# A change to a kernel

A Trainium2 kernel in raw Bass. Each change is traced through the code before it is run; then its result is given, and at the end why.

## The inputs

From the reference program:

~~~python
kernel_name = 'mk_prb_d2_jaxref_r8_58c9eb'
~~~

The reference program's inputs, by name, type and shape:

~~~text
L0_attn_hidden_states: float32 [2, 1024, 128]
L0_attn_q_w: float32 [768, 128]
L0_attn_k_w: float32 [768, 128]
L0_attn_v_w: float32 [192, 128]
L0_attn_a_w: float32 [6, 128]
L0_attn_b_w: float32 [6, 128]
L0_attn_g_w: float32 [192, 128]
L0_attn_o_w: float32 [128, 192]
L0_attn_conv_q_w: float32 [768, 4]
L0_attn_conv_k_w: float32 [768, 4]
L0_attn_conv_v_w: float32 [192, 4]
L0_attn_A_log: float32 [6]
L0_attn_dt_bias: float32 [6]
L0_attn_norm_weight: float32 [192]
L0_ffn_Wqkv: float32 [6, 128, 3072]
L0_ffn_q_scale: float32 [6, 64]
L0_ffn_k_scale: float32 [6, 64]
L0_ffn_Wo: float32 [6, 1024, 128]
L0_ffn_ln_g: float32 [6, 128]
L0_ffn_ln_b: float32 [6, 128]
L0_ffn_W1: float32 [6, 128, 682]
L0_ffn_b1: float32 [6, 682]
L0_ffn_W2: float32 [6, 341, 128]
L0_ffn_b2: float32 [6, 128]
L1_attn_Wq: float32 [128, 128]
L1_attn_bq: float32 [128]
L1_attn_Wk: float32 [128, 128]
L1_attn_bk: float32 [128]
L1_attn_Wv: float32 [128, 128]
L1_attn_bv: float32 [128]
L1_attn_Wo: float32 [128, 128]
L1_attn_bo: float32 [128]
L1_ffn_col_emb: float32 [16, 128]
L1_ffn_gate_w1: float32 [128, 64]
L1_ffn_gate_b1: float32 [64]
L1_ffn_gate_w2: float32 [64, 16]
L1_ffn_gate_b2: float32 [16]
L1_ffn_W_cols: float32 [16, 128, 32]
L1_ffn_b_cols: float32 [16, 32]
L1_ffn_proj_w: float32 [512, 128]
L1_ffn_proj_b: float32 [128]
L1_ffn_ln_g: float32 [128]
L1_ffn_ln_b: float32 [128]
~~~

## The kernel

This version passes the check below. Parts that the changes do not touch are left out, as marked.

~~~python
from contextlib import ExitStack
import numpy as np
import concourse.bass as bass
from concourse import mybir
F32 = mybir.dt.float32
BF16 = mybir.dt.bfloat16
I32 = mybir.dt.int32
ALU = mybir.AluOpType
ACT = mybir.ActivationFunctionType
AX = mybir.AxisListType.X
P = 128
BATCH, SEQ, D = 2, 1024, 128
# ... lines 13 to 18 left out
    def sb(name, shape, dt=F32):
        return ctx.enter_context(nc.sbuf_tensor(name, shape, dt))
# ... lines 21 to 32 left out
def rsqrt(eng, y, x, tmp, low, shift, done, n, tick):
    def step(ins, k):
        ins.then_inc(done, 1)
        eng.wait_ge(done, n + k)
        eng.sem_inc(tick, 1)
# ... lines 38 to 44 left out
        last = eng.tensor_tensor(y, tmp, y, ALU.mult)
# ... lines 46 to 48 left out
def normalise(nc, x, xn, xnT, ident, tag):
    GT = 4
    with ExitStack() as ctx:
        sb, ps, sem = buffers(nc, ctx)
# ... lines 53 to 61 left out
        def _(dve):
# ... lines 63 to 68 left out
            for g in range(NT // GT):
                s = slice(GT * g, GT * g + GT)
                dve.tensor_tensor(xn[:, s, :], x[:, s, :], mv[:, s, 0:1].to_broadcast([P, GT, D]), ALU.subtract).then_inc(centred, 1)
            dve.wait_ge(rs_rdy, RSQRT_STEPS)
            for g in range(NT // GT):
                s = slice(GT * g, GT * g + GT)
                dve.wait_ge(centred, g + 1)
                dve.tensor_tensor(xn[:, s, :], xn[:, s, :],
                                  rstd[:, s].rearrange("p (t o) -> p t o", o=1).to_broadcast([P, GT, D]), ALU.mult).then_inc(xn_rdy, 1)
# ... lines 78 to 96 left out
def gated_delta(nc, x, xn, ident, identb, dram):
    with ExitStack() as ctx:
        sb, ps, sem = buffers(nc, ctx)
# ... lines 100 to 106 left out
        cleared = sem("cleared")
        with ExitStack() as first:
            xnT = first.enter_context(nc.sbuf_tensor("xnT", [P, BATCH, KCONV - 1 + SEQ], F32))
            with nc.Block() as block:
                @block.vector
                def _(dve):
                    dve.memset(xnT[:, :, 0:KCONV - 1], 0.0)
                    dve.memset(vT[:], 0.0).then_inc(cleared, 1)
                    dve.wait_ge(cleared, 1)
            normalise(nc, x, xn, lambda t, n: xnT[:, t // TB, KCONV - 1 + P * (t % TB):KCONV - 1 + P * (t % TB + n)], ident, "n0")
            delta_inputs(nc, ident, xnT, kqT[:, 1], kqT[:, 0], vT, gate, (beta, logdecay), rinv, decay, dram)
        delta_chunks(nc, x[:].rearrange("p t d -> p (t d)"), ident, identb, kqT, vT, gate, beta, logdecay, rinv, decay, dram)
        delta_outputs(nc, x, ident, gate, dram)
GH, HK, HV, KCONV = 6, 128, 32, 4
KD, VD = GH * HK, GH * HV
# ... lines 122 to 127 stand in the diff
def delta_inputs(nc, ident, xnT, qT, kT, vT, gate, beta, rinv, decay, dram):
    beta, logdecay = beta
    with ExitStack() as ctx:
        sb, ps, sem = buffers(nc, ctx)
        w_qkv = sb("d_w_qkv", [P, 2 * KD + VD])
# ... lines 133 to 152 left out
        sums = norms[1]
        w_ld = sem("d_w_ld")
        init = sem("d_init")
# ... lines 156 to 176 left out
        def convolved(f, b):
            if f < GH:
                return qT[:, f, bass.ds(b * SEQ, SEQ)]
            if f < 2 * GH:
                return kT[:, f - GH, bass.ds(b * SEQ, SEQ)]
            return vT[0:rows(f), f - 2 * GH, bass.ds(b * SEQ, SEQ)]
        block = ctx.enter_context(nc.Block())
        @block.sync
        def _(sp):
            for dst, src in ((w_qkv[:], dram["d_w_qkv"]), (w_abg[:], dram["d_w_abg"]), (w_conv[:], dram["d_w_conv"]),
                             (dt_bias[:], dram["d_dt_bias"].broadcast_to([P, GH])),
                             (a_log[:], dram["d_a_log"].broadcast_to([P, GH])), (tri[:], dram["d_tri"])):
                sp.dma_start(dst, src).then_inc(w_ld, 16)
        @block.tensor
        def _(pe):
            pe.wait_ge(w_ld, 96)
            pe.wait_ge(init, 1)
            with pe.Fori(0, BATCH) as b:
                for f in range(NBLK):
# ... lines 196 to 198 left out
                    pe.sem_inc(tick["pe"], 1)
# ... lines 200 to 204 left out
                    if f >= 2:
# ... lines 206 to 209 left out
                        pe.sem_inc(tick["pe"], 1)
# ... lines 211 to 233 left out
        def _(act):
            act.wait_ge(init, 1)
            act.wait_ge(w_ld, 96)
            with act.Fori(0, BATCH) as b:
# ... lines 238 to 245 left out
                for f in range(NBLK):
# ... lines 247 to 251 left out
                    act.sem_inc(tick["act"], 1)
                    act.activation(convolved(f, b), conv[f % 2][0:m, :], ACT.Silu).then_inc(silu_rdy, 1)
                    if f < 2 * GH:
                        act.wait_ge(silu_rdy, i + 3)
                        act.wait_ge(norm_done, b * 2 * GH + f + 1)
                        act.sem_inc(tick["act"], 1)
                        act.activation(sqd[f % 2][:], convolved(f, b), ACT.Square).then_inc(sqd_rdy, 1)
                act.wait_ge(norm_done, b * 2 * GH + 2 * GH + 2)
                act.sem_inc(tick["act"], 1)
# ... lines 261 to 275 left out
            act.activation(decay[:].rearrange("p a t h -> p (a t h)"), sums[:, 0:3 * SMALL], ACT.Exp).then_inc(act_step, 1)
            act.wait_ge(act_step, 4)
        @block.vector
        def _(dve):
            dve.memset(unit[:], 0.0).then_inc(unit_rdy, 1)
            dve.wait_ge(unit_rdy, 1)
            dve.memset(unit[:, 2 * GH - 1:2 * GH], 1.0).then_inc(init, 1)
            dve.sem_inc(conv_rdy, 2)
            dve.sem_inc(silu_rdy, 2)
            dve.sem_inc(norm_done, 2)
            dve.sem_inc(norm_rdy, 1)
            dve.wait_ge(w_ld, 96)
            with dve.Fori(0, BATCH) as b:
                for f in range(NBLK):
# ... lines 290 to 293 left out
                    for j in range(KCONV - 1):
# ... lines 295 to 297 left out
                        dve.sem_inc(tick["dve"], 1)
# ... lines 299 to 304 left out
            def step(ins):
                nonlocal steps
                steps += 1
                ins.then_inc(gate_step, 1)
                dve.wait_ge(gate_step, steps)
            def over(row):
                return row[:].rearrange("p (o h) -> p o h", o=1).to_broadcast([P, NT, GH])
            dve.wait_ge(z_rdy, NT)
            step(dve.tensor_scalar(beta[:], zab[:, :, GH:2 * GH], -EXP_MAX, None, ALU.max))
            step(dve.tensor_tensor(za[:], zab[:, :, 0:GH], over(dt_bias), ALU.add))
# ... lines 315 to 326 left out
            step(dve.scalar_tensor_tensor(logdecay[:], pl[:], -1.0, over(a_log), ALU.mult, ALU.mult))
# ... lines 328 to 336 left out
            pool.wait_ge(rinv_step, RSQRT_STEPS)
            pool.tensor_scalar(rinv[:, 0:GH, :], rinv[:, 0:GH, :], float(HK) ** -0.5, None, ALU.mult).then_inc(rinv_rdy, 1)
            pool.wait_ge(rinv_rdy, 1)
def delta_chunks(nc, spare, ident, identb, kqT, vT, gate, beta, logdecay, rinv, decay, dram):
    with ExitStack() as ctx:
# ... lines 342 to 359 stand in the diff
        kn = carved(0, GH, P)
        bv = [carved(GH * P + VD * i, GH, HV) for i in range(2)]
        out = [carved(GH * P + VD * (2 + i), GH, HV) for i in range(2)]
        rhs = carved(GH * P + VD * 4, GH, HV)
        xs = carved(GH * P + VD * 5, GH, HV)
        xd = sb("c_xd", [P, GH, HV])
        u_ps = [ps(f"c_ups{a}", [P, 512]) for a in range(2)]
        w_ps = [ps(f"c_wps{a}", [P, 512]) for a in range(2)]
# ... lines 368 to 381 stand in the diff
        def has(m):
            return 0 <= m < UNITS
        def place(m):
            return m % BATCH, m % BATCH * TB + m // BATCH
        def tokens(m):
            b, t = place(m)
            return slice(P * t, P * t + P)
        def half(a):
            return slice(HALF * a, HALF * a + HALF)
        def heads(bank, n=P, k=HALF, at=0):
            return bank[:, at:at + k * n].rearrange("p (h t) -> p h t", h=k)
        def columns(x, l, odd):
            lead = " ".join("abc"[:len(x.shape) - 1])
            x = x.rearrange(f"{lead} (n e s) -> {lead} n e s", e=2, s=1 << l)
            return x[..., odd, :]
        def blocked(x, l):
# ... lines 398 to 431 stand in the diff
            def decays(m, a):
# ... lines 433 to 449 stand in the diff
                    h = 2 * p + k
# ... lines 451 to 492 stand in the diff
                    if l < LAST:
                        mm = pe.matmul(w[:, k, :], invT[m % 2][:, h, :], u[:, h, :], start=True, stop=True, skip_group_check=True)
                    else:
                        mm = pe.matmul(w[0:P // 2, k, :], u[P // 2:P, h, :], invT[m % 2][P // 2:P, h, P // 2:P], start=True, stop=True,
                                       skip_group_check=True)
                mm.then_inc(w_done, 1)
            def from_state(m, p):
                b = place(m)[0]
                if p == 0 and m >= 1:
                    pe.wait_ge(s_rdy, m)
                    pe.wait_ge(o_rdy, m)
                for h in (2 * p, 2 * p + 1):
                    for a in range(2):
                        mm = pe.matmul(s_ps[:, VD * a + HV * h:VD * a + HV * h + HV], kqT[:, a, h, tokens(m)], state[b][:, h, :],
                                       start=True, stop=True, skip_group_check=True)
                mm.then_inc(po_done, 1)
            def solve(m, a):
                pe.wait_ge(r_rdy, m + 1)
                pe.wait_ge(ttf_rdy, 2 * m + a + 1)
                for h in range(HALF * a, HALF * a + HALF):
                    mm = pe.matmul(s_ps[:, HV * h:HV * h + HV], invT[m % 2][:, h, :], rhs[:, h, :], start=True, stop=True,
                                   skip_group_check=True)
                mm.then_inc(x_done, 1)
            def to_state(m, p):
                pe.wait_ge(x_rdy, m + 1)
# ... lines 518 to 572 stand in the diff
                rows = slice(0, P) if l < LAST else slice(P // 2, P)
                act.wait_ge(u_done, at_level(m, l, a))
# ... lines 575 to 580 stand in the diff
                if m >= 1:
                    act.wait_ge(od_done, PAIRS * m)
                act.activation(kn[:, half(a), :], heads(g_ps), ACT.Copy).then_inc(kn_rdy, 1)
            def decay_factors(m, a):
                act.wait_ge(gam_done, 2 * m + a + 1)
# ... lines 586 to 606 stand in the diff
                t = place(m)[1]
                po = s_ps[:, 0:2 * VD].rearrange("p (a h v) -> p a h v", a=2, h=GH)
                dve.wait_ge(po_done, PAIRS * m + PAIRS)
                if m >= 2:
                    dve.wait_ge(out_rdy, m - 1)
                dve.tensor_tensor(out[m % 2], po[:, 1], per_head(decay[:, 0], m, HV), ALU.mult)
                if m >= 1:
                    dve.wait_ge(x_done, 2 * m)
                dve.wait_ge(bv_rdy, m + 1)
                for h in range(GH):
                    last = dve.scalar_tensor_tensor(rhs[:, h, :], po[:, 0, h, :], minus[:, t, h:h + 1], bv[m % 2][:, h, :], ALU.mult, ALU.add)
                last.then_inc(r_rdy, 1)
            def solution(m):
                x = heads(s_ps, HV, GH)
                dve.wait_ge(x_done, 2 * m + 2)
                if m >= 1:
                    dve.wait_ge(od_done, PAIRS * m)
                dve.tensor_copy(xs, x)
                dve.tensor_tensor(xd[:], x, per_head(fade, m, HV), ALU.mult).then_inc(x_rdy, 1)
            def advance(m):
                b = place(m)[0]
                dve.wait_ge(od_done, PAIRS * m + PAIRS)
                dve.wait_ge(s_dec, m + 1)
                dve.wait_ge(r_rdy, m + 1)
                dve.tensor_tensor(state[b][:], heads(s_ps, HV, GH, VD), state[b][:], ALU.add).then_inc(s_rdy, 1)
                dve.tensor_tensor(out[m % 2], heads(s_ps, HV, GH), out[m % 2], ALU.add).then_inc(o_rdy, 1)
            def take_values(m):
                dve.wait_ge(v_done, m + 1)
                if m >= 2:
                    dve.wait_ge(r_rdy, m - 1)
                dve.tensor_tensor(bv[m % 2], heads(g_ps, HV, GH), per_head(unnorm, m, HV), ALU.mult).then_inc(bv_rdy, 1)
# ... lines 638 to 653 stand in the diff
                if l < LAST:
                    part = columns(inv[m % 2][:, half(a), :], l, 0)
                    dve.tensor_tensor(part, part, blocked(w, l), ALU.subtract).then_inc(t_rdy, 1)
                else:
# ... lines 658 to 663 stand in the diff
            last.then_inc(init, 1)
            dve.tensor_scalar(minus[:], decay[:, 0], -1.0, None, ALU.mult)
            dve.reciprocal(unnorm[:], r_k).then_inc(small_rdy, 1)
            dve.wait_ge(small_rdy, 2)
            dve.tensor_tensor(gain[:], gain[:], r_k, ALU.mult).then_inc(small_rdy, 1)
# ... lines 669 to 698 stand in the diff
            def over(mask):
                return mask.rearrange("p (o t) -> p o t", o=1).to_broadcast([P, GH, P])
            def sums(m):
                if m >= 1:
                    pool.wait_ge(gam_done, 2 * m)
                pool.tensor_tensor(m1[:], over(tri[:, 0, :]), per_head(logdecay, m, P), ALU.mult).then_inc(m1_rdy, 1)
            def gains(m):
                pool.wait_ge(gt_rdy, 2 * m + 2)
# ... lines 707 to 725 stand in the diff
                if m >= 2:
                    pool.wait_ge(s_rdy, m - 1)
                pool.tensor_tensor(state[b][:], state[b][:], per_head(decay[:, 2], m, HV), ALU.mult).then_inc(s_dec, 1)
            def gated(m):
                t = place(m)[1]
# ... lines 731 to 763 stand in the diff
        nw = sb("o_nw", [P, VD])
        wo = sb("o_wo", [P, len(VB), D])
        sq = [sb(f"o_sq{i}", [P, VD]) for i in range(2)]
        ms = sb("o_ms", [P, NT])
# ... lines 768 to 773 left out
        x_ld, w_ld, ms_rdy, rs_rdy, on_rdy, tp_done, oT_rdy, y_done, x_rdy, tick = (sem("o_" + s) for s in (
            "x_ld", "w_ld", "ms_rdy", "rs_rdy", "on_rdy", "tp_done", "oT_rdy", "y_done", "x_rdy", "tick"))
        block = ctx.enter_context(nc.Block())
        @block.sync
        def _(sp):
            sp.dma_start(nw[:], dram["d_nw"].broadcast_to([P, VD])).then_inc(w_ld, 16)
            sp.dma_start(wo[:], dram["d_wo"]).then_inc(w_ld, 16)
# ... lines 781 to 797 left out
        def _(dve):
# ... lines 799 to 801 left out
            for t in range(NT):
# ... lines 803 to 805 left out
                if t >= 1:
                    dve.wait_ge(y_done, t)
                    dve.tensor_tensor(x[:, t - 1, :], x[:, t - 1, :], yp[(t - 1) % 2][:, 0:D], ALU.add).then_inc(x_rdy, 1)
            dve.wait_ge(y_done, NT)
            dve.tensor_tensor(x[:, NT - 1, :], x[:, NT - 1, :], yp[(NT - 1) % 2][:, 0:D], ALU.add).then_inc(x_rdy, 1)
            dve.wait_ge(x_rdy, NT)
        @block.tensor
        def _(pe):
            pe.wait_ge(w_ld, 32)
            for t in range(NT):
# ... lines 816 to 822 left out
                if t >= 2:
                    pe.wait_ge(x_rdy, t - 1)
# ... lines 825 to 827 left out
def delta_constants():
# ... lines 829 to 831 left out
    blocks = np.stack([(r // (2 * n) == t // (2 * n)) & (t % (2 * n) >= n) & (r % (2 * n) < n)
                       for n in (1 << l for l in range(LEVELS))], 1).astype(np.float32)
# ... lines 834 to 843 left out
DEPTH, HEADS, DH, WIN = 6, 16, 64, 32
# ... lines 845 to 869 left out
def local_layers(nc, x, h0, ident, identb, dram):
    with ExitStack() as ctx:
        sb, ps, sem = buffers(nc, ctx)
# ... lines 873 to 906 left out
        S = ps("l_S", [P, HEADS, 2 * WIN])
        T = [ps(f"l_T{i}", [P, 512]) for i in range(2)]
        O = [ps(f"l_O{i}", [P, 512]) for i in range(2)]
        const_ld = sem("l_const_ld")
        w_ld = [sem(f"l_w_ld{i}") for i in range(2)]
        tab_ld = [sem(f"l_tab_ld{i}") for i in range(2)]
        init = sem("l_init")
# ... lines 914 to 920 left out
        v_done, v_rdy, vw_rdy = (sem("l_" + s) for s in ("v_done", "v_rdy", "vw_rdy"))
        pT_done, pT_rdy, pv_done, oS_rdy, oT_done, oT_rdy, y_done, h_rdy = (sem("l_" + s) for s in (
            "pT_done", "pT_rdy", "pv_done", "oS_rdy", "oT_done", "oT_rdy", "y_done", "h_rdy"))
        x_done, x_rdy, st_rdy, mv_rdy, var_rdy, xn_rdy, xnT_done, xnT_rdy = (sem("l_" + s) for s in (
            "x_done", "x_rdy", "st_rdy", "mv_rdy", "var_rdy", "xn_rdy", "xnT_done", "xnT_rdy"))
        g_done, gl_rdy, a_done, u_rdy, f_done, f_rdy, edge_rdy, side_rdy = (sem("l_" + s) for s in (
# ... lines 927 to 940 left out
        def has(m):
            return 0 <= m < TILES
        @block.sync
        def _(sp):
            def weights(layer, part):
                c0, c1 = WPARTS[part]
                sp.dma_start(wts[layer % 2][:, c0:c1], dram["l_wts"][layer, :, c0:c1]).then_inc(w_ld[layer % 2], 16)
            def tables(layer):
                sp.dma_start(tab[layer % 2][:], dram["l_tables"]).then_inc(tab_ld[layer % 2], 16)
                sp.dma_start(scales[layer % 2][:].rearrange("p a d -> p (a d)"),
                             dram["l_scales"][layer:layer + 1].broadcast_to([P, 4 * DH])).then_inc(tab_ld[layer % 2], 16)
            def spread_values(m):
                p = m % 2
                sp.wait_ge(v_rdy, 2 * m + 2)
                if m >= 2:
                    sp.wait_ge(pv_done, m - 1)
                else:
                    sp.wait_ge(init, 2)
                for e in range(2):
                    r = DH * e
                    if m % TB:
                        sp.dma_start(vw[p][r:r + WIN, 0, :], vn[1 - p][P - WIN:P, e, :]).then_inc(vw_rdy, 16)
                    sp.dma_start(vw[p][r + WIN:r + DH, 0, :], vn[p][0:WIN, e, :]).then_inc(vw_rdy, 16)
                    sp.dma_start(vw[p][r:r + DH, 2, :], vn[p][WIN:WIN + DH, e, :]).then_inc(vw_rdy, 16)
                    if e == 0:
                        sp.dma_start(vw[p][r:r + DH, 3, :], vn[p][DH:P, e, :]).then_inc(vw_rdy, 16)
                    else:
                        sp.dma_start(vw[p][r:r + DH, 1, :], vn[p][0:DH, e, :]).then_inc(vw_rdy, 16)
# ... lines 969 to 971 left out
            sp.dma_start(maskb[:], dram["l_mask"]).then_inc(const_ld, 16)
# ... lines 973 to 977 left out
            for n in range(FIRST_SLOT, LAST_SLOT + 1):
                layer, t = n // NT + 1, n % NT
                if n >= NT and t == 0 and layer < DEPTH:
                    sp.wait_ge(rope_rdy, 4 * n)
                    tables(layer)
                if n >= NT and 6 <= t < 10 and layer < DEPTH:
                    sp.wait_ge(f_done, 4 * (layer - 1))
# ... lines 985 to 988 left out
        def _(pe):
# ... lines 990 to 1004 left out
            def project_v(m):
                for e in range(2):
# ... lines 1007 to 1010 left out
                    pe.matmul(O[e][:], cols(m), w_of(m)[:, C_V + 512 * e:C_V + 512 * e + 512],
                              start=True, stop=True).then_inc(v_done, 1)
# ... lines 1013 to 1327 left out
        def _(dve):
# ... lines 1329 to 1358 left out
            def sums(m):
                dve.wait_ge(e_rdy, m + 1)
                if m >= 1:
                    dve.wait_ge(p_rdy, m)
                dve.tensor_reduce(rs[:], sd[m % 2][:], AX, ALU.add).then_inc(rs_sum, 1)
                dve.wait_ge(rs_sum, m + 1)
                dve.reciprocal(rs[:], rs[:]).then_inc(rs_rdy, 1)
# ... lines 1366 to 1494 left out
                def step(ins, k):
                    ins.then_inc(rn_step, 1)
                    pool.wait_ge(rn_step, base + k)
# ... lines 1498 to 1515 left out
                def step(ins, j):
                    ins.then_inc(rn_step, 1)
                    pool.wait_ge(rn_step, base + j)
# ... lines 1519 to 1560 left out
def local_layer_constants():
    half = np.arange(0, DH, 2, dtype=np.float32)
# ... lines 1563 to 1592 left out
AH, AD = 16, D // 16
SPAN = 3 * P
QUADS, GROUP = 4, 4
VW, VS = 32, 16
RING = 3
def windowed_attention(nc, x, xnT, ident, dram):
    with ExitStack() as ctx:
        sb, ps, sem = buffers(nc, ctx)
# ... lines 1601 to 1613 left out
        inv = sb("a_inv", [P, AH])
        on = sb("a_on", [P, D])
        onT = sb("a_onT", [P, P])
        s_ps = [ps(f"a_s{i}", [P, 512]) for i in range(GROUP)]
        t_ps = [ps(f"a_t{i}", [P, 512]) for i in range(2)]
# ... lines 1619 to 1630 left out
        def has(t):
            return 0 <= t < NT
        def near(t):
            return -1 if t % TB else 0, 1 if t % TB < TB - 1 else 0
        def cols(t):
            lo, hi = near(t)
            return P * (1 + lo), P * (2 + hi)
        def around(t):
            lo, hi = near(t)
# ... lines 1640 to 1646 left out
        def _(pe):
# ... lines 1648 to 1672 left out
            def values(t, quads):
                lo, hi = near(t)
# ... lines 1675 to 1774 left out
        def _(dve):
# ... lines 1776 to 1790 left out
            def divide(t):
                heads = m_ps[:].rearrange("q (h e) -> q h e", h=AH)
# ... lines 1793 to 1833 left out
        def _(pool):
# ... lines 1835 to 1837 left out
            def clear(t, j):
                lo, hi = near(t)
                heads = slice(GROUP * j, GROUP * j + GROUP)
# ... lines 1841 to 1870 left out
def column_mixture(nc, x, xn, xnT, ident, dram):
    with ExitStack() as ctx:
        sb, ps, sem = buffers(nc, ctx)
# ... lines 1874 to 1916 left out
        def over(small, n):
            return small.rearrange("p (t o) -> p t o", o=1).to_broadcast([P, small.shape[1], n])
# ... lines 1919 to 1932 left out
        def _(pe):
# ... lines 1934 to 1937 left out
            def columns(g):
                for c in range(CB):
                    project(NG + g * CB + c, w[:, P * c:P * c + P], P, g)
# ... lines 1941 to 2140 left out
        sb, ps, sem = buffers(nc, ctx)
        x = sb("x", [P, NT, D])
        xn = sb("xn", [P, NT, D])
        ident = sb("ident", [P, P])
# ... lines 2145 to 2160 left out
def kernel(L0_attn_hidden_states, L0_attn_q_w, L0_attn_k_w, L0_attn_v_w, L0_attn_a_w, L0_attn_b_w, L0_attn_g_w, L0_attn_o_w,
# ... lines 2162 to 2174 left out
    tri, causal, blocks = delta_constants()
# ... lines 2176 to 2194 left out
    dram = {k: nc.dram_tensor("in_" + k, a.shape, mybir.dt.from_np(a.dtype), kind="ExternalInput").ap() for k, a in arrays.items()}
# ... lines 2196 to 2199 left out
~~~

## The check

Each version is built for the chip and then run in the instruction-level simulator with its race detector on. The run must end, and the outputs must be finite and agree with the reference within bounds. A version can fail by a data race, a semaphore race, a deadlock, NaN or inf, wrong values, a read of memory that it has not written, or a refusal by the build. The simulator fills memory that was never written with NaN and refuses most reads of bytes that still belong to an earlier tile.

## Change 1, to the kernel above

~~~diff
--- before.py
+++ after.py
@@ -122,6 +122,9 @@
 VB = [(0, 128), (128, VD - 128)]
 NBLK = 2 * GH + len(VB)
 LEVELS = 7
+FIRST, LAST = 4, LEVELS - 1
+BLK = 1 << FIRST
+PROBS = GH * P // BLK
 SMALL = NT * GH
 SERIES = range(15, 1, -2)
 GATE_G = 13 + len(SERIES)
@@ -342,18 +345,24 @@
         sb, ps, sem = buffers(nc, ctx)
         tri = sb("c_tri", [P, 3, P])
         causal = sb("c_causal", [P, P], BF16)
-        blocks = sb("c_blocks", [P, LEVELS, P], BF16)
+        blocks = sb("c_blocks", [P, LAST - FIRST, P], BF16)
         gain = sb("c_gain", [P, NT, GH])
         fade = sb("c_fade", [P, NT, GH])
         unnorm = sb("c_unnorm", [P, NT, GH])
         minus = sb("c_minus", [P, NT, GH])
         m1 = sb("c_m1", [P, GH, P])
         gt = sb("c_gt", [P, GH, P])
-        amt = [sb(f"c_amt{i}", [P, GH, 2, P]) for i in range(2)]
-        atm = [sb(f"c_atm{i}", [P, GH, P]) for i in range(3)]
+        amt = [sb(f"c_amt{i}", [P, GH, 2, P]) for i in range(3)]
+        atm = [sb(f"c_atm{i}", [P, GH, P]) for i in range(LAST - FIRST)]
         inv = [sb(f"c_inv{i}", [P, GH, P]) for i in range(2)]
         invT = [sb(f"c_invT{i}", [P, GH, P]) for i in range(2)]
         u = sb("c_u", [P, GH, P // 2])
+        eye = sb("c_eye", [PROBS, BLK, BLK])
+        bm = sb("c_bm", [PROBS, BLK, BLK])
+        bx = sb("c_bx", [PROBS, BLK, BLK])
+        bt = sb("c_bt", [PROBS, BLK, BLK])
+        lower_out = [nc.dram_tensor(f"c_lower_out{i}", (GH, P + 1, P), F32).ap() for i in range(2)]
+        first_in = [nc.dram_tensor(f"c_first_in{i}", (GH, P + 1, P), F32).ap() for i in range(2)]
         state = [sb(f"c_state{i}", [P, GH, HV]) for i in range(BATCH)]
         def carved(at, n, width):
             return spare[:, at:at + n * width].rearrange("p (h v) -> p h v", h=n)
@@ -368,14 +377,15 @@
         t_ps = [ps(f"c_tps{a}", [P, 512]) for a in range(2)]
         g_ps = ps("c_gps", [P, 512])
         s_ps = ps("c_sps", [P, 512])
-        (const_ld, small_rdy, scaled, init, m1_rdy, v_done, bv_rdy, gam_done, gt_rdy, gtc_rdy, kq_done, amt_rdy, atm_rdy, tt0_rdy,
-         t0_done, t0_rdy, u_done, u_rdy, w_done, t_rdy, ttf_rdy, tt_done, tt_rdy, kT_done, kn_rdy, po_done, r_rdy, x_done, x_rdy,
+        (const_ld, small_rdy, scaled, init, cleared, m1_rdy, v_done, bv_rdy, gam_done, gt_rdy, gtc_rdy, kq_done, amt_rdy, atm_rdy,
+         ao_done, bm_ld, bx_step, bx_rdy, xo_done, inv_ld,
+         u_done, u_rdy, w_done, t_rdy, ttf_rdy, tt_done, tt_rdy, kT_done, kn_rdy, po_done, r_rdy, x_done, x_rdy,
          od_done, s_dec, s_rdy, o_rdy, out_rdy) = (sem("c_" + s) for s in (
-            "const_ld small_rdy scaled init m1_rdy v_done bv_rdy gam_done gt_rdy gtc_rdy kq_done amt_rdy atm_rdy tt0_rdy "
-            "t0_done t0_rdy u_done u_rdy w_done t_rdy ttf_rdy tt_done tt_rdy kT_done kn_rdy po_done r_rdy x_done x_rdy "
+            "const_ld small_rdy scaled init cleared m1_rdy v_done bv_rdy gam_done gt_rdy gtc_rdy kq_done amt_rdy atm_rdy "
+            "ao_done bm_ld bx_step bx_rdy xo_done inv_ld "
+            "u_done u_rdy w_done t_rdy ttf_rdy tt_done tt_rdy kT_done kn_rdy po_done r_rdy x_done x_rdy "
             "od_done s_dec s_rdy o_rdy out_rdy").split())
         UNITS = BATCH * TB
-        LAST = LEVELS - 1
         HALF = GH // 2
         PAIRS = GH // 2
         block = ctx.enter_context(nc.Block())
@@ -398,34 +408,68 @@
             lead = " ".join("abc"[:len(x.shape) - 1])
             return x.rearrange(f"{lead} (n s) -> {lead} n s", s=1 << l)
         def at_level(m, l, a):
-            return 2 * LAST * m + 2 * (l - 1) + a + 1
+            return 2 * (LAST - FIRST + 1) * m + 2 * (l - FIRST) + a + 1
         def at_turn(m, l, a):
-            return 2 * (LAST - 1) * m + 2 * (l - 1) + a + 1
+            return 2 * (LAST - FIRST + 1) * m + 2 * (l - FIRST + 1) + a + 1
+        def at_change(m, l, a):
+            return 2 * (LAST - FIRST) * m + 2 * (l - FIRST) + a + 1
+        def rows_of(matrix):
+            return bass.AP(tensor=matrix.tensor, offset=0, ap=[[P, P], [(P + 1) * P, GH], [1, P]])
+        def diagonal_of(matrix):
+            return bass.AP(tensor=matrix.tensor, offset=0, ap=[[BLK * (P + 1), PROBS], [P, BLK], [1, BLK]])
         def per_head(small, m, n):
             t = place(m)[1]
             return small[:, t:t + 1, :].rearrange("p o h -> p h o").to_broadcast([P, GH, n])
-        def turned_level(s, l):
-            return (s, l - 1) if l >= 2 else None
         @block.sync
         def _(sp):
             sp.dma_start(tri[:], dram["d_tri"]).then_inc(const_ld, 16)
             sp.dma_start(causal[:], dram["d_causal"]).then_inc(const_ld, 16)
-            sp.dma_start(blocks[:], dram["d_blocks"]).then_inc(const_ld, 16)
+            sp.dma_start(blocks[:], dram["d_blocks"][:, FIRST:LAST, :]).then_inc(const_ld, 16)
+            sp.dma_start(eye[:], dram["ident"][0:BLK, 0:BLK].rearrange("(o i) c -> o i c", o=1).broadcast_to([PROBS, BLK, BLK]))\
+              .then_inc(const_ld, 16)
+            sp.wait_ge(cleared, 1)
+            for i in range(2):
+                sp.dma_start(rows_of(first_in[i]), inv[0][:]).then_inc(xo_done, 16)
+            sp.wait_ge(xo_done, 32)
+            for m in range(UNITS):
+                sp.wait_ge(amt_rdy, PAIRS * m + PAIRS)
+                if m >= 2:
+                    sp.wait_ge(bm_ld, 16 * (m - 1))
+                sp.dma_start(rows_of(lower_out[m % 2]), amt[m % 3][:, :, 0, :]).then_inc(ao_done, 16)
+                sp.wait_ge(ao_done, 16 * (m + 1))
+                if m >= 1:
+                    sp.wait_ge(bx_rdy, m)
+                sp.dma_start(bm[:], diagonal_of(lower_out[m % 2])).then_inc(bm_ld, 16)
+                sp.wait_ge(bx_rdy, m + 1)
+                if m >= 2:
+                    sp.wait_ge(inv_ld, 16 * (m - 1))
+                sp.dma_start(diagonal_of(first_in[m % 2]), bx[:]).then_inc(xo_done, 16)
+                sp.wait_ge(xo_done, 32 + 16 * (m + 1))
+                if m >= 2:
+                    sp.wait_ge(u_done, at_level(m - 2, LAST, 1))
+                    sp.wait_ge(tt_done, at_turn(m - 2, LAST - 1, 1))
+                sp.dma_start(inv[m % 2][:], rows_of(first_in[m % 2])).then_inc(inv_ld, 16)
         @block.tensor
         def _(pe):
             def turn_values(m):
-                if m >= 1:
-                    pe.wait_ge(amt_rdy, PAIRS * m)
+                if has(m - 2):
+                    pe.wait_ge(kn_rdy, 2 * (m - 2) + 2)
+                else:
+                    pe.wait_ge(gt_rdy, 2 * (m + 1) + 2)
                 for c, (c0, cn) in enumerate(VB):
                     mm = pe.transpose(g_ps[:, c0:c0 + cn], vT[0:cn, c, tokens(m)], ident[0:cn, 0:cn])
                 mm.then_inc(v_done, 1)
             def turn_keys(m, a):
                 if a == 1:
                     pe.wait_ge(kn_rdy, 2 * m + 1)
+                elif has(m + 3):
+                    pe.wait_ge(gt_rdy, 2 * (m + 3) + 2)
                 elif has(m + 2):
-                    pe.wait_ge(bv_rdy, m + 3)
+                    pe.wait_ge(amt_rdy, PAIRS * (m + 3))
+                elif has(m + 1):
+                    pe.wait_ge(bv_rdy, m + 2)
                 else:
-                    pe.wait_ge(amt_rdy, PAIRS * UNITS)
+                    pe.wait_ge(kn_rdy, 2 * m)
                 for k in range(HALF):
                     mm = pe.transpose(heads(g_ps)[:, k, :], kqT[:, 0, HALF * a + k, tokens(m)], ident[:])
                 mm.then_inc(kT_done, 1)
@@ -433,17 +477,17 @@
                 pe.wait_ge(m1_rdy, m + 1)
                 if a == 1:
                     pe.wait_ge(gt_rdy, 2 * m + 1)
-                elif has(m - 2):
-                    pe.wait_ge(kn_rdy, 2 * (m - 2) + 2)
-                else:
-                    pe.wait_ge(bv_rdy, m + 1)
+                elif m >= 1:
+                    pe.wait_ge(amt_rdy, PAIRS * m)
                 pe.matmul(heads(g_ps), identb[:], causal[:].rearrange("p (o t) -> p o t", o=1).to_broadcast([P, HALF, P]),
                           start=True, stop=False, skip_group_check=True)
                 pe.matmul(heads(g_ps), tri[:, 1, :], m1[:, half(a), :], start=False, stop=True, skip_group_check=True)\
                   .then_inc(gam_done, 1)
             def products(m, p):
-                if p == 0:
-                    pe.wait_ge(gt_rdy, 2 * m + 2)
+                if p == 0 and m >= 1:
+                    pe.wait_ge(bv_rdy, m)
+                elif p == 0:
+                    pe.wait_ge(gt_rdy, 2)
                 else:
                     pe.wait_ge(amt_rdy, PAIRS * m + p)
                 for k in range(2):
@@ -451,42 +495,35 @@
                     mm = pe.matmul(g_ps[:, 2 * P * k:2 * P * k + 2 * P], kqT[:, 0, h, tokens(m)], kqT[:, :, h, tokens(m)],
                                    start=True, stop=True, skip_group_check=True)
                 mm.then_inc(kq_done, 1)
-            def first_turn(m, a):
-                pe.wait_ge(atm_rdy, LAST * m + 1)
-                if m >= 1:
-                    pe.wait_ge(tt_rdy, at_turn(m - 1, LAST - 1, a))
-                for k in range(HALF):
-                    mm = pe.transpose(heads(t_ps[a])[:, k, :], atm[0][:, HALF * a + k, :], ident[:])
-                mm.then_inc(t0_done, 1)
             def lower(m, l, a):
                 if l < LAST:
-                    pe.wait_ge(atm_rdy, LAST * m + l + 1)
-                if l == 1:
-                    pe.wait_ge(t0_rdy, 2 * m + a + 1)
+                    pe.wait_ge(atm_rdy, (LAST - FIRST) * m + l - FIRST + 1)
+                if l == FIRST:
+                    pe.wait_ge(inv_ld, 16 * (m + 1))
                 else:
-                    pe.wait_ge(t_rdy, at_turn(m, l - 1, a))
+                    pe.wait_ge(t_rdy, at_change(m, l - 1, a))
                 for k in range(HALF):
                     h, bank = HALF * a + k, heads(u_ps[a], P // 2)
                     if l < LAST:
-                        mm = pe.matmul(bank[:, k, :], atm[l % 3][:, h, :], columns(inv[m % 2][:, h, :], l, 0), start=True, stop=True,
+                        mm = pe.matmul(bank[:, k, :], atm[l - FIRST][:, h, :], columns(inv[m % 2][:, h, :], l, 0), start=True, stop=True,
                                        skip_group_check=True)
                     else:
-                        mm = pe.matmul(bank[P // 2:P, k, :], amt[m % 2][0:P // 2, h, 0, P // 2:P], inv[m % 2][0:P // 2, h, 0:P // 2],
+                        mm = pe.matmul(bank[P // 2:P, k, :], amt[m % 3][0:P // 2, h, 0, P // 2:P], inv[m % 2][0:P // 2, h, 0:P // 2],
                                        start=True, stop=True, skip_group_check=True)
                 mm.then_inc(u_done, 1)
             def turn_inverse(m, l, a):
-                pe.wait_ge(t_rdy, at_turn(m, l, a))
+                if l < FIRST:
+                    pe.wait_ge(inv_ld, 16 * (m + 1))
+                else:
+                    pe.wait_ge(t_rdy, at_change(m, l, a))
                 for k in range(HALF):
                     mm = pe.transpose(heads(t_ps[a])[:, k, :], inv[m % 2][:, HALF * a + k, :], ident[:])
                 mm.then_inc(tt_done, 1)
             def left(m, l, a):
                 pe.wait_ge(u_rdy, at_level(m, l, a))
-                if l >= 2:
-                    pe.wait_ge(tt_rdy, at_turn(m, l - 1, a))
-                else:
-                    pe.wait_ge(tt0_rdy, m + 1)
-                    if m >= 1:
-                        pe.wait_ge(ttf_rdy, 2 * (m - 1) + a + 1)
+                pe.wait_ge(tt_rdy, at_turn(m, l - 1, a))
+                if l == FIRST and m >= 1:
+                    pe.wait_ge(ttf_rdy, 2 * (m - 1) + a + 1)
                 for k in range(HALF):
                     h = HALF * a + k
                     w = heads(w_ps[a], P // 2)
@@ -518,55 +555,54 @@
                 pe.wait_ge(kn_rdy, 2 * m + 2)
                 for h in (2 * p, 2 * p + 1):
                     pe.matmul(s_ps[:, VD + HV * h:VD + HV * h + HV], kn[:, h, :], xd[:, h, :], start=True, stop=True, skip_group_check=True)
-                    mm = pe.matmul(s_ps[:, HV * h:HV * h + HV], amt[m % 2][:, h, 1, :], xs[:, h, :], start=True, stop=True,
+                    mm = pe.matmul(s_ps[:, HV * h:HV * h + HV], amt[m % 3][:, h, 1, :], xs[:, h, :], start=True, stop=True,
                                    skip_group_check=True)
                 mm.then_inc(od_done, 1)
-            def behind_lower(s, l, a):
-                if l == 1 and has(s - 1):
-                    from_state(s - 1, a)
-                if l == 2 and a == 0 and has(s - 1):
-                    turn_keys(s - 1, 1)
-                if l == 2 and a == 1 and has(s + 1):
-                    decays(s + 1, 0)
-                if l == 3 and a == 0 and has(s + 1):
-                    decays(s + 1, 1)
-                if l == 4 and a == 0 and has(s - 1):
-                    to_state(s - 1, 2)
-                if l == 4 and a == 1 and has(s + 1):
-                    products(s + 1, 0)
-                if l == 5 and a == 0 and has(s + 1):
-                    products(s + 1, 2)
-                if l == LAST and a == 1 and has(s + 1):
-                    first_turn(s + 1, 0)
-            def behind_left(s, l, a):
-                if l == 1 and a == 0 and has(s - 1):
-                    from_state(s - 1, 2)
-                if l == 1 and a == 0 and has(s + 1):
+            pe.wait_ge(const_ld, 64)
+            pe.wait_ge(init, 1)
+            for s in range(-2, UNITS + 1):
+                for p in range(PAIRS):
+                    if has(s + 1):
+                        products(s + 1, p)
+                    if has(s - 1):
+                        from_state(s - 1, p)
+                if has(s + 2):
+                    decays(s + 2, 0)
+                for a in range(2):
+                    if has(s):
+                        turn_inverse(s, FIRST - 1, a)
+                if has(s + 2):
+                    decays(s + 2, 1)
+                for a in range(2):
+                    if has(s):
+                        lower(s, FIRST, a)
+                    if has(s - 1):
+                        turn_keys(s - 1, a)
+                for a in range(2):
+                    if has(s):
+                        left(s, FIRST, a)
+                    if has(s - 1):
+                        solve(s - 1, a)
+                for a in range(2):
+                    if has(s):
+                        lower(s, FIRST + 1, a)
+                        turn_inverse(s, FIRST, a)
+                    if has(s - 1):
+                        to_state(s - 1, a)
+                for a in range(2):
+                    if has(s):
+                        left(s, FIRST + 1, a)
+                    if a == 0 and has(s - 1):
+                        to_state(s - 1, 2)
+                if has(s + 1):
                     turn_values(s + 1)
-                if l == 1 and a == 1 and has(s - 1):
-                    turn_keys(s - 1, 0)
-                if l == 2 and has(s - 1):
-                    solve(s - 1, a)
-                if l == 3 and has(s - 1):
-                    to_state(s - 1, a)
-                if l == 4 and a == 0 and has(s + 1):
-                    products(s + 1, 1)
-                if l == LAST and a == 0 and has(s + 1):
-                    first_turn(s + 1, 1)
-            pe.wait_ge(const_ld, 48)
-            pe.wait_ge(init, 1)
-            for s in range(-1, UNITS + 1):
-                for l in range(1, LEVELS):
-                    for a in range(2):
-                        if has(s):
-                            lower(s, l, a)
-                            if l >= 2:
-                                turn_inverse(s, l - 1, a)
-                        behind_lower(s, l, a)
-                    for a in range(2):
-                        if has(s):
-                            left(s, l, a)
-                        behind_left(s, l, a)
+                for a in range(2):
+                    if has(s):
+                        lower(s, LAST, a)
+                        turn_inverse(s, FIRST + 1, a)
+                for a in range(2):
+                    if has(s):
+                        left(s, LAST, a)
         @block.scalar
         def _(act):
             def keep_lower(m, l, a):
@@ -575,6 +611,8 @@
                 act.activation(u[rows, half(a), :], heads(u_ps[a], P // 2)[rows], ACT.Copy).then_inc(u_rdy, 1)
             def keep_turned(m, l, a):
                 act.wait_ge(tt_done, at_turn(m, l, a))
+                if l < FIRST and m >= 2:
+                    act.wait_ge(x_done, 2 * (m - 1))
                 act.activation(invT[m % 2][:, half(a), :], heads(t_ps[a]), ACT.Copy).then_inc(tt_rdy, 1)
             def keep_keys(m, a):
                 act.wait_ge(kT_done, 2 * m + a + 1)
@@ -586,21 +624,24 @@
                 if m >= 1:
                     act.wait_ge(amt_rdy, PAIRS * m)
                 act.activation(gt[:, half(a), :], heads(g_ps), ACT.Exp).then_inc(gt_rdy, 1)
-            for s in range(-1, UNITS + 1):
-                for l in range(1, LEVELS):
+            for s in range(-2, UNITS + 1):
+                if has(s + 2):
+                    decay_factors(s + 2, 0)
+                for a in range(2):
+                    if has(s):
+                        keep_turned(s, FIRST - 1, a)
+                if has(s + 2):
+                    decay_factors(s + 2, 1)
+                for a in range(2):
+                    if has(s):
+                        keep_lower(s, FIRST, a)
+                    if has(s - 1):
+                        keep_keys(s - 1, a)
+                for l in range(FIRST + 1, LAST + 1):
                     for a in range(2):
                         if has(s):
                             keep_lower(s, l, a)
-                            if l >= 2:
-                                keep_turned(s, l - 1, a)
-                        if l == 2 and a == 0 and has(s - 1):
-                            keep_keys(s - 1, 1)
-                        if l == 2 and a == 1 and has(s + 1):
-                            decay_factors(s + 1, 0)
-                        if l == 3 and a == 0 and has(s + 1):
-                            decay_factors(s + 1, 1)
-                    if l == 1 and has(s - 1):
-                        keep_keys(s - 1, 0)
+                            keep_turned(s, l - 1, a)
         @block.vector
         def _(dve):
             def residual(m):
@@ -638,16 +679,14 @@
             def weigh(m, p):
                 dve.wait_ge(kq_done, PAIRS * m + p + 1)
                 dve.wait_ge(gtc_rdy, m + 1)
-                if m >= 2:
-                    dve.wait_ge(od_done, PAIRS * (m - 1))
-                    dve.wait_ge(atm_rdy, LAST * (m - 1))
+                if m >= 3:
+                    dve.wait_ge(od_done, PAIRS * (m - 2))
+                    dve.wait_ge(atm_rdy, (LAST - FIRST) * (m - 2))
+                    dve.wait_ge(ao_done, 16 * (m - 2))
+                    dve.wait_ge(u_done, at_level(m - 3, LAST, 1))
                 both = gt[:, 2 * p:2 * p + 2, :].rearrange("p h (o t) -> p h o t", o=1).to_broadcast([P, 2, 2, P])
-                dve.tensor_tensor(amt[m % 2][:, 2 * p:2 * p + 2], g_ps[:].rearrange("p (h a t) -> p h a t", h=2, a=2), both, ALU.mult)\
+                dve.tensor_tensor(amt[m % 3][:, 2 * p:2 * p + 2], g_ps[:].rearrange("p (h a t) -> p h a t", h=2, a=2), both, ALU.mult)\
                    .then_inc(amt_rdy, 1)
-            def first_inverse(m, a):
-                dve.wait_ge(t0_done, 2 * m + a + 1)
-                dve.tensor_tensor(inv[m % 2][:, half(a), :], ident[:].rearrange("p (o t) -> p o t", o=1).to_broadcast([P, HALF, P]),
-                                  heads(t_ps[a]), ALU.subtract).then_inc(t0_rdy, 1)
             def change(m, l, a):
                 dve.wait_ge(w_done, at_level(m, l, a))
                 w = heads(w_ps[a], P // 2)
@@ -658,6 +697,7 @@
                     part = invT[m % 2][0:P // 2, half(a), P // 2:P]
                     dve.tensor_tensor(part, part, w[0:P // 2], ALU.subtract).then_inc(ttf_rdy, 1)
             r_k = rinv[:, GH:2 * GH, :].rearrange("p h t -> p t h")
+            dve.memset(inv[0][:], 0.0).then_inc(cleared, 1)
             dve.tensor_tensor(gain[:], beta[:], r_k, ALU.mult).then_inc(small_rdy, 1)
             for b in range(BATCH):
                 last = dve.memset(state[b][:], 0.0)
@@ -669,30 +709,27 @@
             dve.wait_ge(small_rdy, 3)
             dve.tensor_tensor(fade[:], gain[:], decay[:, 1], ALU.mult).then_inc(small_rdy, 1)
             dve.wait_ge(small_rdy, 4)
-            for s in range(-1, UNITS + 1):
-                for l in range(1, LEVELS):
-                    if l == 5 and has(s + 1):
-                        weigh(s + 1, 2)
-                    if l == 4 and has(s - 1):
-                        advance(s - 1)
-                    if l == 4 and has(s + 1):
-                        weigh(s + 1, 0)
-                    if l == LAST and has(s + 1):
-                        first_inverse(s + 1, 0)
+            for s in range(-2, UNITS + 1):
+                for p in range(PAIRS):
+                    if has(s + 1):
+                        weigh(s + 1, p)
+                if has(s - 1):
+                    residual(s - 1)
+                for a in range(2):
                     if has(s):
-                        change(s, l, 0)
-                    if l == 1 and has(s - 1):
-                        residual(s - 1)
-                    if l == 1 and has(s + 1):
-                        take_values(s + 1)
-                    if l == 4 and has(s + 1):
-                        weigh(s + 1, 1)
-                    if l == LAST and has(s + 1):
-                        first_inverse(s + 1, 1)
+                        change(s, FIRST, a)
+                if has(s - 1):
+                    solution(s - 1)
+                for a in range(2):
                     if has(s):
-                        change(s, l, 1)
-                    if l == 2 and has(s - 1):
-                        solution(s - 1)
+                        change(s, FIRST + 1, a)
+                if has(s - 1):
+                    advance(s - 1)
+                if has(s + 1):
+                    take_values(s + 1)
+                for a in range(2):
+                    if has(s):
+                        change(s, LAST, a)
             dve.wait_ge(out_rdy, UNITS)
         @block.gpsimd
         def _(pool):
@@ -707,19 +744,27 @@
                 pool.tensor_tensor(gt[:], gt[:], per_head(gain, m, P), ALU.mult).then_inc(gtc_rdy, 1)
             def level(m, l):
                 pool.wait_ge(amt_rdy, PAIRS * m + PAIRS)
-                if l >= 4:
-                    pool.wait_ge(u_done, at_level(m, l - 3, 1))
-                elif l == 3:
-                    pool.wait_ge(t0_done, 2 * m + 2)
-                    pool.wait_ge(tt0_rdy, m + 1)
-                elif m >= 1:
-                    pool.wait_ge(u_done, at_level(m - 1, l + 3, 1))
-                pool.tensor_tensor(atm[l % 3][:], amt[m % 2][:, :, 0, :], over(blocks[:, l, :]), ALU.mult).then_inc(atm_rdy, 1)
-            def first_turned(m):
-                pool.wait_ge(atm_rdy, LAST * m + 1)
-                if m >= 2:
-                    pool.wait_ge(x_done, 2 * (m - 1))
-                pool.tensor_tensor(invT[m % 2][:], over(ident[:]), atm[0][:], ALU.subtract).then_inc(tt0_rdy, 1)
+                if m >= 1:
+                    pool.wait_ge(u_done, at_level(m - 1, l, 1))
+                pool.tensor_tensor(atm[l - FIRST][:], amt[m % 3][:, :, 0, :], over(blocks[:, l - FIRST, :]), ALU.mult).then_inc(atm_rdy, 1)
+            def block_inverse(m, lo, hi):
+                def step(ins, k):
+                    ins.then_inc(bx_step, 1)
+                    pool.wait_ge(bx_step, 2 * (BLK - 1) * m + k)
+                if lo == 0:
+                    pool.wait_ge(const_ld, 64)
+                    pool.wait_ge(bm_ld, 16 * (m + 1))
+                    if m >= 1:
+                        pool.wait_ge(xo_done, 32 + 16 * m)
+                    pool.tensor_copy(bx[:], eye[:])
+                for j in range(lo, hi):
+                    n, w = BLK - 1 - j, j + 1
+                    factor = bm[:, j, j + 1:BLK].rearrange("p (i o) -> p i o", o=1).to_broadcast([PROBS, n, w])
+                    step(pool.tensor_tensor(bt[:, 0:n, 0:w], factor, bx[:, j:j + 1, 0:w].to_broadcast([PROBS, n, w]), ALU.mult), 2 * j + 1)
+                    last = pool.tensor_tensor(bx[:, j + 1:BLK, 0:w], bx[:, j + 1:BLK, 0:w], bt[:, 0:n, 0:w], ALU.subtract)
+                    step(last, 2 * j + 2)
+                if hi == BLK - 1:
+                    pool.sem_inc(bx_rdy, 1)
             def fade_state(m):
                 b = place(m)[0]
                 pool.wait_ge(po_done, PAIRS * m + PAIRS)
@@ -731,33 +776,27 @@
                 tile = gate[:, t, :].rearrange("p (h v) -> p h v", h=GH)
                 pool.wait_ge(o_rdy, m + 1)
                 pool.tensor_tensor(tile, out[m % 2], tile, ALU.mult).then_inc(out_rdy, 1)
-            pool.wait_ge(const_ld, 48)
+            pool.wait_ge(const_ld, 64)
             sums(0)
             r_q = rinv[:, 0:GH, :].rearrange("p h (t o) -> p t h o", o=1).to_broadcast([P, NT, GH, HV])
             gates = gate[:].rearrange("p t (h v) -> p t h v", h=GH)
             pool.tensor_tensor(gates, gates, r_q, ALU.mult).then_inc(scaled, 1)
             pool.wait_ge(small_rdy, 4)
             pool.wait_ge(scaled, 1)
-            for s in range(-1, UNITS + 1):
-                if has(s):
-                    level(s, 3)
+            for s in range(-2, UNITS + 1):
                 if has(s - 1):
                     fade_state(s - 1)
-                if has(s):
-                    level(s, 4)
+                if has(s + 2):
+                    gains(s + 2)
+                if has(s + 3):
+                    sums(s + 3)
                 if has(s + 1):
-                    gains(s + 1)
-                if has(s):
-                    level(s, 5)
+                    block_inverse(s + 1, 0, BLK - 1)
+                for l in range(FIRST, LAST):
+                    if has(s + 1):
+                        level(s + 1, l)
                 if has(s - 1):
                     gated(s - 1)
-                if has(s + 2):
-                    sums(s + 2)
-                if has(s + 1):
-                    level(s + 1, 0)
-                    first_turned(s + 1)
-                    level(s + 1, 1)
-                    level(s + 1, 2)
 def delta_outputs(nc, x, ident, og, dram):
     with ExitStack() as ctx:
         sb, ps, sem = buffers(nc, ctx)
~~~

### Trace

1. The diff, hunk by hunk.
- Constants: FIRST=4, LAST=6, BLK=16, PROBS=6·128/16=48.
- SBUF: `blocks` shrinks to 2 levels, `amt` grows to 3 buffers, `atm` drops to 2; `eye`, `bm`, `bx`, `bt` [48,16,16] are new, with DRAM `lower_out`, `first_in` (6,129,128).
- Semaphores: `cleared, ao_done, bm_ld, bx_step, bx_rdy, xo_done, inv_ld` arrive; `tt0_rdy, t0_done, t0_rdy` go.
- Index helpers: `at_level`, `at_turn`, `at_change`, `rows_of`, `diagonal_of`.
- SP: a chain amt → lower_out → bm, then bx → first_in → inv.
- PE: g_ps waits and the whole schedule. ACT: schedule, and an x_done wait before invT.
- DVE: `weigh` waits, the memset of inv[0], schedule.
- Pool: `level`, the new `block_inverse`, schedule.

2. Addresses. Block q=8h+n starts at 2064q, and 8·2064=16512=129·128, so head h, rows and columns 16n are hit exactly. The last element is 47·2064+15·128+15=98943, below 99072. `rows_of` writes 128 rows of each head, and the blocks lie inside them. No unwritten DRAM is read: first_in is filled with zeros from `inv[0]` after `cleared`, with xo_done 32 waited. In bounds.

3. Arithmetic. `bm[q,j,i]` holds amt[row j, column i], which is A[i,j]. Step j subtracts A[i,j]·bx[j,0:j+1] from rows i>j. That is forward substitution from the identity, giving the lower-triangular inverse. Levels 4, 5 and 6 then merge blocks of 16, 32 and 64. The values agree with what `inv` held before level 4 in the old scheme.

4. Counts. u_done, u_rdy and w_done get 6 per unit: at_level(m,4,0)=6m+1, and at_level(m,6,1)=6m+6. tt_done gets l=3,4,5, 6 per unit: at_turn(m,3,0)=6m+1. t_rdy gets l=4,5, 4 per unit: at_change(m,5,1)=4m+4. atm_rdy gets 2 per unit. const_ld: four DMAs, 64. All agree.

5. Bank g_ps. s=-2: decays(0,0) and (0,1), the second behind gt_rdy 1. s=-1: products(0,0) behind gt_rdy 2; decays(1,0) behind amt_rdy 3; values(0) behind gt_rdy 4. s=0: products(1,0) behind bv_rdy 1. Middle, s=5: decays(7,0) behind amt_rdy 21; keys(4,0) behind gt_rdy 16; values(6) behind kn_rdy 10. End: keys(13,0) at s=14 behind amt_rdy 48, keys(14,0) behind bv_rdy 16, keys(15,0) behind kn_rdy 30. Each names the last reader of the bank.

6. Banks t_ps, u_ps, w_ps. `turn_inverse(s,3,a)` follows left(s-1,6,a), which waited tt_rdy at_turn(s-1,5,a). `lower` follows a `left` that waited u_rdy. `left` at level 4 waits ttf_rdy, and at 5 and 6 it comes behind the t_rdy waits of `lower`. No bank is overwritten early.

7. SBUF reuse. amt[m%3]: `weigh` waits for od_done 3(m-2), atm_rdy 2(m-2), ao_done 16(m-2) and u_done at_level(m-3,6,1), which are its four readers. inv[m%2]: SP waits for u_done at_level(m-2,6,1) and tt_done at_turn(m-2,5,1). invT: x_done 2(m-1) covers solve(m-2). lower_out, bm and first_in are held by bm_ld, bx_rdy and inv_ld.

8. Cycle? At s, Pool's gains(s+2) needs decays(s+2,1), which sits on PE after turn_inverse(s). That needs inv_ld 16(s+1), hence block_inverse(s), which Pool ran at s-1. block_inverse(s+1) needs products(s+1), issued first on PE. ACT's keep_turned(s,3) needs solve(s-2), PE's trip s-1. Nothing points forward; no deadlock.

9. inv_ld across DMAs. Can load m+1 be in flight beside load m when PE waits 16(m+1)? For m≤13, bx_rdy m+2 follows gains(m+2), whose gt_rdy comes from ACT behind keep_turned(m,3), so load m has landed. For m=14, gains(16) does not exist: load 15 is held by inv_ld 224, u_done and tt_done of unit 13, amt_rdy 48, ao_done 256, bx_rdy 16 and xo_done. Whether the wait for 240 could be met by mixed increments is left in doubt here; the Trainium skill's DMA page warns of two DMAs in flight on one semaphore. It is confined to the last unit and far off in time.

10. Pool, inside `block_inverse`. At m=0: const_ld 64 and bm_ld 16 are waited, then `pool.tensor_copy(bx[:], eye[:])`, with no `then_inc`. The next instruction, j=0, is `pool.tensor_tensor(bt[:, 0:n, 0:w], factor, bx[:, j:j+1, 0:w]...)`, with n=15, w=1: it reads bx[:,0,0], bytes the copy just wrote. Is there any wait between? `step` puts its wait after the multiply, for bx_step 1, and that is the multiply's own increment. The copy signals nothing, and no wait before the multiply covers it.

11. Does queue order close it? The Trainium skill's GPSIMD page says completion gates what waits on the semaphore and does not hold back the next Pool instruction. Its demonstrated stale read is across cores, while here both instructions cover partitions 0–47, so each core reads its own partitions, and on silicon the per-core order may well save it. The check orders accesses by semaphores, though, and the code treats same-engine dependences as needing waits: the removed `first_turned` had Pool wait on its own atm_rdy, `rinv_step` and `scaled` are waited on Pool too, and every other dependence in this very loop goes through `step`. Only the copy is left out. The subtract at j=0 reads bx behind bx_step 1.

12. Other neighbours. bt rewritten at j+1 is behind bx_step 2j+2. `bx_rdy` is raised after the final step's wait. The copy at m≥1 is behind xo_done 32+16m, so the DMA read of bx is over. `level` reads amt behind amt_rdy. These hold.

13. Weighing. Space grows by about 6 KiB and the total cannot be formed. Schedule, counts, addresses and arithmetic hold. One ordering is missing: bx copy → first multiply, met in unit 0 on every schedule; inv_ld between loads 14 and 15, much later, is in doubt. The first to be reported should be the read of `bx` racing the Pool copy: a data race. The remaining doubt is whether the detector counts Pool's per-core program order as an order.

Verdict before the run: it fails with a data race (chance of passing: 24 in 100).

### Result

The version failed with a data race.

~~~text
RaceCondition: Single-core race (core 0)
READ(c_bx) without proper synchronization with prior op WRITE(c_bx) which is Pool instruction #43, but this READ is only synchronized with Pool instructions through #40.
Prior Instruction I-5390 :  PL TensorCopy wait:S[c_bm_ld]>=16 out=[dt.float32@c_bx_set:[[256, 48], [1, 256]]] in=[dt.float32@c_eye_set:[[256, 48], [1, 256]]] 
Current Instruction I-5391 :  PL TensorTensor out=[dt.float32@c_bt_set:[[256, 48], [16, 15]]] in=[dt.float32@c_bm_set+1:[[256, 48], [1, 15]], dt.float32@c_bx_set:[[256, 48], [0, 15], [1, 1]]] op=AluOpType.mult  update:S[c_bx_step]++1
Prior Instruction Traceback:
  File
~~~

## Trying a fix

Step 10 found this: I-5390 is the TensorCopy writing c_bx, Pool #43, and I-5391 the j=0 multiply, synchronised only through #40. The copy needs a counted wait. As a precaution for step 9's sharing of inv_ld, load m is also held until load m-1 lands.

~~~diff
--- before.py
+++ after.py
@@ -442,6 +442,6 @@
                 sp.dma_start(bm[:], diagonal_of(lower_out[m % 2])).then_inc(bm_ld, 16)
                 sp.wait_ge(bx_rdy, m + 1)
-                if m >= 2:
-                    sp.wait_ge(inv_ld, 16 * (m - 1))
+                if m >= 1:
+                    sp.wait_ge(inv_ld, 16 * m)
                 sp.dma_start(diagonal_of(first_in[m % 2]), bx[:]).then_inc(xo_done, 16)
                 sp.wait_ge(xo_done, 32 + 16 * (m + 1))
@@ -751,5 +751,5 @@
                 def step(ins, k):
                     ins.then_inc(bx_step, 1)
-                    pool.wait_ge(bx_step, 2 * (BLK - 1) * m + k)
+                    pool.wait_ge(bx_step, (2 * BLK - 1) * m + k)
                 if lo == 0:
                     pool.wait_ge(const_ld, 64)
@@ -757,11 +757,11 @@
                     if m >= 1:
                         pool.wait_ge(xo_done, 32 + 16 * m)
-                    pool.tensor_copy(bx[:], eye[:])
+                    step(pool.tensor_copy(bx[:], eye[:]), 1)
                 for j in range(lo, hi):
                     n, w = BLK - 1 - j, j + 1
                     factor = bm[:, j, j + 1:BLK].rearrange("p (i o) -> p i o", o=1).to_broadcast([PROBS, n, w])
-                    step(pool.tensor_tensor(bt[:, 0:n, 0:w], factor, bx[:, j:j + 1, 0:w].to_broadcast([PROBS, n, w]), ALU.mult), 2 * j + 1)
+                    step(pool.tensor_tensor(bt[:, 0:n, 0:w], factor, bx[:, j:j + 1, 0:w].to_broadcast([PROBS, n, w]), ALU.mult), 2 * j + 2)
                     last = pool.tensor_tensor(bx[:, j + 1:BLK, 0:w], bx[:, j + 1:BLK, 0:w], bt[:, 0:n, 0:w], ALU.subtract)
-                    step(last, 2 * j + 2)
+                    step(last, 2 * j + 3)
                 if hi == BLK - 1:
                     pool.sem_inc(bx_rdy, 1)
~~~

The copy now counts as step 1 and its wait precedes the first multiply. Each unit makes 1 + 2·15 = 31 increments, matching 2·BLK - 1, and the last subtract has k = 31. Waiting for inv_ld 16·m before load m orders consecutive loads and depends only on a DMA already issued, so it adds no cycle. No space changes. The remaining risk is a second ordering or numerical fault that the early stop hid. Chance of passing: 82 in 100.

The patched version passed the check.

The run confirms the repaired version under the check; the patched version was not run on a chip. The patch cures the fault: the copy has its own increment and wait before the first multiply. The SP hunk makes SP wait for load 14's own count before it issues load 15. It is a precaution for the sharing of `inv_ld`.

## Why change 1 failed

The deciding rule is the message's: a Pool read needs synchronisation with the prior Pool write. Before the change, `first_turned` built `invT` in one Pool instruction, behind a wait on Pool's own `atm_rdy`, with no initialising copy.

The Trainium skill's GPSIMD page says that completion gates only what waits on the semaphore, without holding back the next Pool instruction. Its measured stale read is across cores. Here both instructions take `bx` from the same start partition, so each core reads its own share. Whether the missing wait would do harm on a chip is not settled here, since neither version was run on one.

The trace in hindsight. Steps 10 and 11 decided it. The result settles the doubt left in step 13: the checker does not take Pool program order as an order. It does not settle step 11's "may well save it", which concerns silicon.

Step 9's doubt concerned `inv_ld`, shared by loads 14 and 15; the patched version waits for load 14's own count. SP already waits, before load 15, for ao_done 256, the full count of a store issued on its queue after load 14. Step 9's "far off in time" is a guess about timing.

To carry over. When a chain of Pool instructions is added with a helper that increments and waits, check that the initialising write ahead of the loop is also ordered, through the helper or by another counted wait or an explicit drain, before the first read of that buffer.
